# Mixture-of-experts stage: two-column row indices for the gate gather and output scatter, per-half semaphores for the gate gather, expert weights loaded in smaller paced DMAs, and the Vector tile loop unrolled by two

A Trainium2 kernel in raw Bass, reviewed for correctness before it was run.

## The reference

~~~python
import numpy as np
import jax
import jax.numpy as jnp
def _softmax(x, axis=-1):
    return jax.nn.softmax(x, axis=axis)
def _gelu(x):
    return jax.nn.gelu(x, approximate=True)
def _silu(x):
    return jax.nn.silu(x)
def _sigmoid(x):
    return jax.nn.sigmoid(x)
def _layernorm(x, axis=-1, eps=1e-05):
    m = jnp.mean(x, axis=axis, keepdims=True)
    v = jnp.var(x, axis=axis, keepdims=True)
    return (x - m) / jnp.sqrt(v + eps)
def _scatter_add(tgt, idx, src, axis=0):
    return tgt.at[idx].add(src)
def _segment_sum(src, seg, n):
    return jax.ops.segment_sum(src, seg, n)
kernel_name = 'mk_gnn_ffn_d1_gnn_r8_4796fd'
def setup_inputs(seed: int=0):
    np.random.seed(seed)
    _w = jnp.asarray
    def _rec_inputs():
        import jax
        import jax.numpy as jnp
        _gk = jax.random.key(seed)
        x = -8.776e-05 + 1 * jax.random.normal(jax.random.fold_in(_gk, 1), (6250, 512), jnp.float32)
        src = jax.random.randint(jax.random.fold_in(_gk, 2), (100000,), 0, 6250, jnp.int32)
        dst = jax.random.randint(jax.random.fold_in(_gk, 3), (100000,), 0, 6250, jnp.int32)
        _o = jnp.argsort(dst, stable=True)
        src = src[_o]
        dst = dst[_o]
        return (x, src, dst)
    x, src, dst = _rec_inputs()
    def _L0_gnn_setup():
        import jax, jax.numpy as jnp
        import numpy as np
        N, E, D = (1250, 20000, 512)
        def _sage_layer(h, src, dst, W_self, W_neigh, b, n_nodes):
            agg = jax.ops.segment_sum(h[src], dst, num_segments=n_nodes)
            deg = jax.ops.segment_sum(jnp.ones_like(dst, dtype=h.dtype), dst, num_segments=n_nodes)
            h_neigh = agg / jnp.maximum(deg, 1.0)[:, None]
            return jax.nn.relu(h @ W_self + h_neigh @ W_neigh + b)
        key = jax.random.key(seed)
        ks = jax.random.split(key, 8)
        scale = 1.0 / np.sqrt(D)
        return {'feats': jax.random.normal(ks[0], (N, D), dtype=jnp.float32), 'src': jax.random.randint(ks[1], (E,), 0, N, dtype=jnp.int32), 'dst': jax.random.randint(ks[2], (E,), 0, N, dtype=jnp.int32), 'W_self1': jax.random.normal(ks[3], (D, D), dtype=jnp.float32) * scale, 'W_neigh1': jax.random.normal(ks[4], (D, D), dtype=jnp.float32) * scale, 'b1': jnp.zeros((D,), dtype=jnp.float32), 'W_self2': jax.random.normal(ks[5], (D, D), dtype=jnp.float32) * scale, 'W_neigh2': jax.random.normal(ks[6], (D, D), dtype=jnp.float32) * scale, 'b2': jnp.zeros((D,), dtype=jnp.float32)}
    _L0_gnn_all = _L0_gnn_setup()
    _L0_gnn_in = {k: v for k, v in _L0_gnn_all.items() if k in ('W_self1', 'W_neigh1', 'b1', 'W_self2', 'W_neigh2', 'b2')}
    del _L0_gnn_all
    def _L0_ffn_setup():
        import jax, jax.numpy as jnp
        import numpy as np
        EPS = 1e-05
        TOP_K = 2
        def _moe_forward(x, Wg, W1, b1, W2, b2, gamma, beta):
            B, S, D = x.shape
            xf = x.reshape(-1, D)
            logits = xf @ Wg
            topv, topi = jax.lax.top_k(logits, TOP_K)
            gate_w = jax.nn.softmax(topv, axis=-1)
            h = jax.nn.relu(jnp.einsum('td,edh->teh', xf, W1) + b1[None])
            y = jnp.einsum('teh,ehd->ted', h, W2) + b2[None]
            mu = jnp.mean(y, axis=-1, keepdims=True)
            var = jnp.mean((y - mu) ** 2, axis=-1, keepdims=True)
            y = (y - mu) / jnp.sqrt(var + EPS) * gamma[None] + beta[None]
            y_sel = jnp.take_along_axis(y, topi[:, :, None], axis=1)
            out = jnp.sum(gate_w[:, :, None] * y_sel, axis=1)
            return out.reshape(B, S, D)
        key = jax.random.key(seed)
        ks = jax.random.split(key, 8)
        B, S, D, H, E = (4, 256, 512, 512, 8)
        sd = lambda fan_in: 1.0 / np.sqrt(fan_in)
        x = jax.random.normal(ks[0], (B, S, D), dtype=jnp.float32)
        Wg = jax.random.uniform(ks[1], (D, E), jnp.float32, -sd(D), sd(D))
        W1 = jax.random.uniform(ks[2], (E, D, H), jnp.float32, -sd(D), sd(D))
        b1 = jax.random.uniform(ks[3], (E, H), jnp.float32, -sd(D), sd(D))
        W2 = jax.random.uniform(ks[4], (E, H, D), jnp.float32, -sd(H), sd(H))
        b2 = jax.random.uniform(ks[5], (E, D), jnp.float32, -sd(H), sd(H))
        gamma = jnp.ones((E, D), jnp.float32)
        beta = jnp.zeros((E, D), jnp.float32)
        return {'x': x, 'Wg': Wg, 'W1': W1, 'b1': b1, 'W2': W2, 'b2': b2, 'gamma': gamma, 'beta': beta}
    _L0_ffn_all = _L0_ffn_setup()
    _L0_ffn_in = {k: v for k, v in _L0_ffn_all.items() if k in ('Wg', 'W1', 'b1', 'W2', 'b2', 'gamma', 'beta')}
    del _L0_ffn_all
    return {'x': x, 'src': src, 'dst': dst, 'L0_gnn_W_self1': _L0_gnn_in['W_self1'], 'L0_gnn_W_neigh1': _L0_gnn_in['W_neigh1'], 'L0_gnn_b1': _L0_gnn_in['b1'], 'L0_gnn_W_self2': _L0_gnn_in['W_self2'], 'L0_gnn_W_neigh2': _L0_gnn_in['W_neigh2'], 'L0_gnn_b2': _L0_gnn_in['b2'], 'L0_ffn_Wg': _L0_ffn_in['Wg'], 'L0_ffn_W1': _L0_ffn_in['W1'], 'L0_ffn_b1': _L0_ffn_in['b1'], 'L0_ffn_W2': _L0_ffn_in['W2'], 'L0_ffn_b2': _L0_ffn_in['b2'], 'L0_ffn_gamma': _L0_ffn_in['gamma'], 'L0_ffn_beta': _L0_ffn_in['beta']}
def reference(x, src, dst, L0_gnn_W_self1, L0_gnn_W_neigh1, L0_gnn_b1, L0_gnn_W_self2, L0_gnn_W_neigh2, L0_gnn_b2, L0_ffn_Wg, L0_ffn_W1, L0_ffn_b1, L0_ffn_W2, L0_ffn_b2, L0_ffn_gamma, L0_ffn_beta):
    import jax
    import jax.numpy as jnp
    def _L0_gnn_ref(feats, src, dst, W_self1, W_neigh1, b1, W_self2, W_neigh2, b2):
        import jax, jax.numpy as jnp
        import numpy as np
        N, E, D = (1250, 20000, 512)
        def _sage_layer(h, src, dst, W_self, W_neigh, b, n_nodes):
            agg = jax.ops.segment_sum(h[src], dst, num_segments=n_nodes)
            deg = jax.ops.segment_sum(jnp.ones_like(dst, dtype=h.dtype), dst, num_segments=n_nodes)
            h_neigh = agg / jnp.maximum(deg, 1.0)[:, None]
            return jax.nn.relu(h @ W_self + h_neigh @ W_neigh + b)
        n_nodes = feats.shape[0]
        h = _sage_layer(feats, src, dst, W_self1, W_neigh1, b1, n_nodes)
        h = _sage_layer(h, src, dst, W_self2, W_neigh2, b2, n_nodes)
        return h
    def _L0_ffn_ref(x, Wg, W1, b1, W2, b2, gamma, beta):
        import jax, jax.numpy as jnp
        import numpy as np
        EPS = 1e-05
        TOP_K = 2
        def _moe_forward(x, Wg, W1, b1, W2, b2, gamma, beta):
            B, S, D = x.shape
            xf = x.reshape(-1, D)
            logits = xf @ Wg
            topv, topi = jax.lax.top_k(logits, TOP_K)
            gate_w = jax.nn.softmax(topv, axis=-1)
            h = jax.nn.relu(jnp.einsum('td,edh->teh', xf, W1) + b1[None])
            y = jnp.einsum('teh,ehd->ted', h, W2) + b2[None]
            mu = jnp.mean(y, axis=-1, keepdims=True)
            var = jnp.mean((y - mu) ** 2, axis=-1, keepdims=True)
            y = (y - mu) / jnp.sqrt(var + EPS) * gamma[None] + beta[None]
            y_sel = jnp.take_along_axis(y, topi[:, :, None], axis=1)
            out = jnp.sum(gate_w[:, :, None] * y_sel, axis=1)
            return out.reshape(B, S, D)
        return _moe_forward(x, Wg, W1, b1, W2, b2, gamma, beta)
    x = x + _L0_gnn_ref(_layernorm(x, axis=-1), src, dst, L0_gnn_W_self1, L0_gnn_W_neigh1, L0_gnn_b1, L0_gnn_W_self2, L0_gnn_W_neigh2, L0_gnn_b2)
    x = x + _L0_ffn_ref(_layernorm(x, axis=-1)[None], L0_ffn_Wg, L0_ffn_W1, L0_ffn_b1, L0_ffn_W2, L0_ffn_b2, L0_ffn_gamma, L0_ffn_beta)[0]
    return x
_drawn_inputs = setup_inputs
def setup_inputs(seed=0):
    import zlib
    import numpy as np
    out = dict(_drawn_inputs(seed))
    spreads = {'L0_gnn_b1': (0.0, 0.1),
     'L0_gnn_b2': (0.0, 0.1),
     'L0_ffn_gamma': (1.0, 0.2),
     'L0_ffn_beta': (0.0, 0.1)}
    factors = {}
    for name, (base, spread) in spreads.items():
        noise = np.random.default_rng([zlib.crc32(name.encode()), seed]).standard_normal(out[name].shape)
        drawn = base * np.exp(spread * noise) if base else spread * noise
        out[name] = jnp.asarray(drawn.astype(out[name].dtype))
    for name, factor in factors.items():
        out[name] = (out[name] * factor).astype(out[name].dtype)
    return out
~~~

## The kernel before

This version passed the check below.

Parts that the change does not touch are left out, as marked.

~~~python
from contextlib import ExitStack
import numpy as np
import concourse.bass as bass
from concourse import mybir
F32 = mybir.dt.float32
F32R = mybir.dt.float32r
I32 = mybir.dt.int32
U32 = mybir.dt.uint32
ALU = mybir.AluOpType
ACT = mybir.ActivationFunctionType
AX = mybir.AxisListType
P = 128
N, D, E = 6250, 512, 100000
NE = 8
KC = D // P
NT = -(-N // P)
LAST = N - P
EPS = 1e-5
PACK = 1024
ST = 17
RING = 6
EB, EP = 7, 112
ET = EB * EP
ETP = ET + ST
FAR = 1.0e6
TT = -(-E // P)
SLOTS = 28
FLY = 14
BATCH = 4
assert SLOTS % FLY == 0 and SLOTS % BATCH == 0
LAG = ST + BATCH - 1
assert LAG % BATCH == 0 and SLOTS > LAG + BATCH
SELW = 3
WHOLE = (2, 5, 8, 11, 14)
NSPLIT = ST - len(WHOLE)
NSEL = -(-ST // SELW)
LN_ROWS = 4
LN_CH = -(-N // (P * LN_ROWS))
LN_BUF = 4
LN_IN = 5
LN_LEFT = N - (LN_CH - 1) * P * LN_ROWS
assert 0 < LN_LEFT <= P
EVEN = 96
TE = NT + 1
REGION = TE * P
COLS = NE * TE
DUP = NT * P - N
MID = N // 2
AHEAD = 2
LEAST = 2
YT = 2 * NT + LEAST * NE + 1
TQ = YT + 1
LQ = AHEAD + YT + TE
NB = NE * KC
def start_of(g):
    return min(g * P, LAST)
def build(nc, x, src, dst, w_self1, w_neigh1, b1, w_self2, w_neigh2, b2, Wg, W1, eb1, W2, eb2, gamma, beta, out):
    xn_d = nc.dram_tensor("xn_scratch", (N, D), F32, kind="Internal").ap()
    h1_d = nc.dram_tensor("h1_scratch", (N, D), F32, kind="Internal").ap()
    xn2_d = nc.dram_tensor("xn2_scratch", (N, D), F32, kind="Internal").ap()
    gate_d = nc.dram_tensor("gate_scratch", (N, NE), F32, kind="Internal").ap()
    wsplit_d = nc.dram_tensor("expert_weights_scratch", (NB, P, 2, 2, D), F32, kind="Internal").ap()
    with ExitStack() as ctx:
        def sem(name):
            return ctx.enter_context(nc.semaphore(name))
        def sbc(c, name, shape, dt=F32):
            return c.enter_context(nc.sbuf_tensor(name, shape, dt))
# ... lines 68 to 74 left out
        iota = sb("iota", [P, P])
        srcT = sb("srcT", [P, ETP], I32)
        dstT = sb("dstT", [P, ETP])
        start_col = sb("start_col", [P, NT + 1])
# ... lines 79 to 84 left out
        rsel = sb("rsel", [2, 2])
        rseli = sb("rseli", [2, 2], I32)
        tab_tile = sb("tab_tile", [1, NT], I32)
        tab_need = sb("tab_need", [1, ET // BATCH], I32)
        tab_extra = sb("tab_extra", [1, NT + 1], I32)
        tab_tiles = sb("tab_tiles", [1, NE + 1], I32)
        tab_end = sb("tab_end", [1, 3], I32)
        tab_use = sb("tab_use", [1, TQ], I32)
        rank0 = sb("rank0", [P, NE, TE])
        iota_c = sb("iota_c", [P, COLS])
# ... lines 95 to 97 left out
        tri = sb("tri", [P, NE, NE])
        lstq = sb("lstq", [P, LQ], I32)
        validq = sb("validq", [P, LQ])
        b1T = sb("b1T", [P, NE, KC])
        b1_rows = sb("b1_rows", [NB, P])
        wts_all = sb("wts", [P, 4, 2, KC, D], F32R)
        wts = [wts_all[:, 2 * i:2 * i + 2] for i in range(2)]
        wts_e = wts_all[:].rearrange("p a h k n -> p (a h k n)").rearrange(
            "p (r k h m n) -> p r k h m n", r=2, k=KC, h=2, m=2)
        store_all = sb("store_all", [P, 32, D])
# ... lines 108 to 114 left out
        run = sb("run", [P, NE])
        with ExitStack() as c1:
            ln_in = [store_all[:, i * LN_ROWS:(i + 1) * LN_ROWS] for i in range(LN_IN)]
            ln_out = [store_all[:, LN_IN * LN_ROWS:(LN_IN + 1) * LN_ROWS] if i < 1 else
# ... lines 119 to 123 left out
            ln_b = [sbc(c1, f"ln_b{i}", [P, LN_ROWS]) for i in range(2)]
            ed_i = sbc(c1, "ed_i", [EP, 2, EB, P], I32)
            ed_f = sbc(c1, "ed_f", [EP, 2, EB, P])
            t_max = sbc(c1, "t_max", [EP, EB])
            t_min = sbc(c1, "t_min", [EP, EB])
            tid_i = sbc(c1, "tid_i", [EP, EB], I32)
            tid = sbc(c1, "tid", [EP, EB])
            thr_i = sbc(c1, "thr_i", [P, NT], I32)
            thr = sbc(c1, "thr", [P, NT])
            thr_lo = sbc(c1, "thr_lo", [P, NT])
            thr_hi = sbc(c1, "thr_hi", [P, NT])
            iota_i = sbc(c1, "iota_i", [P, P], I32)
            cmp_m = sbc(c1, "cmp_m", [EP, NT, EB])
            cmp_v = sbc(c1, "cmp_v", [EP, NT, EB])
# ... lines 138 to 153 left out
            need = sbc(c1, "need", [EP, EB])
            rank_i = sbc(c1, "rank_i", [P, NE, TE], I32)
            col_i = sbc(c1, "col_i", [P, COLS], I32)
            part_i = sbc(c1, "part_i", [P, 1], I32)
            part = sbc(c1, "part", [P, 1])
            ecol_i = sbc(c1, "ecol_i", [P, NE, NE], I32)
            erow_i = sbc(c1, "erow_i", [P, NE, NE], I32)
            ecol = sbc(c1, "ecol", [P, NE, NE])
            erow = sbc(c1, "erow", [P, NE, NE])
        with ExitStack() as c2:
            r_hi = sbc(c2, "r_hi", [P, RING, D], F32R)
            r_lo = sbc(c2, "r_lo", [P, RING, D], F32R)
# ... lines 166 to 198 left out
            place = sbc(c2, "place", [P, 2])
            place_i = sbc(c2, "place_i", [P, 2], I32)
            row_i = sbc(c2, "row_i", [P, 2], I32)
            row_f = sbc(c2, "row_f", [P, 2])
            col_f = sbc(c2, "col_f", [P, 2])
            tq_i = sbc(c2, "tq_i", [1, TQ], I32)
            tq = sbc(c2, "tq", [1, TQ])
            ebase_i = sbc(c2, "ebase_i", [P, NE], I32)
            ebase = sbc(c2, "ebase", [P, NE])
        with ExitStack() as c3:
            m_x2, m_y2 = store_all[:, 13:15], store_all[:, 15:17]
            m_h, m_yb, m_n, m_ng = (store_all[:, i] for i in range(4))
            m_hr = store_all[:, 6].rearrange("p (k n) -> p k n", k=KC)
            gbb = store_all[:, 7:13].rearrange("p (r i) d -> p r i d", r=2)
            m_xT = sbc(c3, "m_xT", [P, 2, KC, P], F32R)
            m_hT = sbc(c3, "m_hT", [P, 2, KC, P], F32R)
            m_bst = sbc(c3, "m_bst", [P, 6])
            m_mv = sbc(c3, "m_mv", [P, 2])
            m_std = sbc(c3, "m_std", [P, 1])
            m_r = sbc(c3, "m_r", [P, 1])
            m_rg = sbc(c3, "m_rg", [P, 1])
            m_b = sbc(c3, "m_b", [P, 1])
            m_g = sbc(c3, "m_g", [P, 2 * NE])
            m_gs = sbc(c3, "m_gs", [P, 1])
            idx_x = sbc(c3, "idx_x", [P, 2], I32)
            idx_g = sbc(c3, "idx_g", [P, 1], I32)
            idx_s = sbc(c3, "idx_s", [P, 1], I32)
            nrow = sbc(c3, "nrow", [P, NE])
            valid = sbc(c3, "valid", [P, NE, TE])
            ntile = sbc(c3, "ntile", [P, NE])
            t_tri = sbc(c3, "t_tri", [P, NE, NE])
            tcum = sbc(c3, "tcum", [P, NE])
            t_odd = sbc(c3, "t_odd", [1, 1], I32)
            t_cmp = sbc(c3, "t_cmp", [1, TQ, NE])
            t_e = sbc(c3, "t_e", [1, TQ])
            lst_d = sbc(c3, "lst_d", [P, NE, TE])
            lst_0 = sbc(c3, "lst_0", [P, NE])
            lall = sbc(c3, "lall", [P, NE, TE + 1])
            lst_v = sbc(c3, "lst_v", [P, NE, TE])
            lst = sbc(c3, "lst", [P, NE, TE], I32)
            gap, gexp, gsum, g0, g1 = (store_all[:, 18, i * NT:(i + 1) * NT] for i in range(5))
            gm, gm1 = (store_all[:, 19 + i, 0:NT * NE].rearrange("p (n e) -> p n e", e=NE) for i in range(2))
        ps = ctx.enter_context(nc.psum_tensor("ps", [P, 8, 512], F32))
# ... lines 242 to 274 left out
        s_wst = sem("s_wst")
        s_expert = [sem(f"s_expert{i}") for i in range(2)]
        s_whi = sem("s_whi")
        s_wlo = sem("s_wlo")
# ... lines 279 to 281 left out
        s_gate_st = sem("s_gate_st")
        s_pick = sem("s_pick")
        s_lst = sem("s_lst")
        names = ("iota sel arr slot hi lo seg hix lox segx node rdeg0 rdeg evac aggT aggHi aggLo self selfT selfHi "
                 "selfLo selfUsed dense res store xt bst mv std rstd nmr xn2 xT xTc logit lg mx ix e01 mask both pref "
                 "run prod place oh listed xst").split()
        L = [{n: sem(f"s{l + 1}_{n}") for n in names if (n[:4] != "rdeg" if l else n not in
              ("xt bst mv std rstd nmr xn2 xT xTc logit lg mx ix e01 mask both pref run prod place "
               "oh listed xst").split())} for l in range(2)]
        s_rows = [sem(f"s_rows{k}") for k in range(FLY)]
        s_cnt = sem("s_cnt")
        M = {n: sem(f"m_{n}") for n in ("xT xHi xLo h hc hT hr hHi hLo y yb bst mv std r rg b norm gam out "
                                        "g gs idx idxg idxs scat").split()}
        M["x"] = [sem(f"m_x{i}") for i in range(2)]
        CONST, CONSTV = 23, 25
        SPARE = 6
        PLACE = 5
        TAB_DONE = 36
        NEED_DONE = 34
        EXPERT = 16 * (KC + 3)
        GATED = 8
        STORED = 16 * (NT + 1)
        CNT_DONE = 13
        ENDS = CNT_DONE - 3
        LISTED = 2 * NE + 2
        block = ctx.enter_context(nc.Block())
        def value(eng, cell, top):
            return eng.value_load(cell, min_val=0, max_val=top)
        def all_tiles(eng):
            return eng.value_load(tab_tiles[0:1, NE:NE + 1], min_val=2 * NT, max_val=YT - 2)
        def last_but_one(eng):
            return eng.value_load(tab_end[0:1, 0:1], min_val=2 * NT - 2, max_val=YT - 4)
        def weights_hi(act, n, par):
            act.wait_ge(s_raw, n * 32 + 32)
            for m in range(2):
                act.activation(wts[par][:, m, 0], w_raw[:, m], ACT.Copy).then_inc(s_whi, 1)
        def weights_lo(dve, n, par):
            for m in range(2):
                dve.wait_ge(s_whi, n * 2 + m + 1)
                dve.tensor_tensor(wts[par][:, m, 1], w_raw[:, m], wts[par][:, m, 0].bitcast(F32),
                                  ALU.subtract).then_inc(s_wlo, 1)
        def ln_part(t, c):
# ... lines 324 to 342 left out
        def alone(eng, semaphore, v):
            eng.wait_ge(semaphore, v)
            eng.sem_inc(s_passed, 1)
        def within(v, top):
            return v if isinstance(v, int) else v.with_bounds(min_val=0, max_val=top)
        def layer(eng, step, hooks, table, opening=None, tail=None, loop_end=None, early=None, lead=0, last=0, drain=None):
            back = max([d for fs in hooks.values() for _, d in fs] + [2 if early else 0])
            def tile(g, more={}):
                def cell(t, i):
                    return t[0:1, i:i + 1] if isinstance(g, int) else t[0:1, bass.ds(i, 1)]
                packed = value(eng, cell(table, g), ET * PACK + ET)
                t0, n = within(packed // PACK, ET), within(packed % PACK, ET)
                if opening:
                    opening(g, t0)
                for k in range(ST + 1):
                    for f, d in hooks.get(k, []):
                        if not isinstance(g, int) or g >= max(d, 0):
                            f(g - d)
                    for f in more.get(k, []):
                        f(g - (back + 1))
                    if k < ST:
                        step(k, g, None, t0 + k)
                with eng.If_lt(eng.to_reg(0), eng.to_reg(n)):
                    x0 = value(eng, cell(tab_extra, g), NT * ET)
                    with eng.Fori(0, n) as j:
                        step(ST, g, x0 + j, within(t0 + ST + j, ETP - 1))
                    if loop_end:
                        loop_end(x0 + n)
# ... lines 371 to 374 left out
            if early:
                with eng.Fori(back + 1, back + 1 + NB) as g:
                    tile(g, early)
            with eng.Fori(back + 1 + (NB if early else lead), NT - last) as g:
                tile(g)
            for g in range(NT - last, NT):
                tile(g)
            if drain:
                drain(NT - 1)
            for g in range(NT, NT + back if not drain else NT):
                for k in sorted(hooks):
                    for f, d in hooks[k]:
# ... lines 387 to 409 left out
        def _(sp):
# ... lines 411 to 423 left out
            def load_set(n, wa, wb):
                if not (isinstance(n, int) and n == 0):
                    sp.wait_ge(s_wset, n)
                sp.dma_start(w_raw[:, 0], wa.rearrange("(k p) n -> p k n", p=P)).then_inc(s_raw, 16)
# ... lines 428 to 430 left out
            sp.dma_start(wg_s[:], Wg.rearrange("(k p) e -> p k e", p=P)).then_inc(s_wg, 16)
            sp.dma_start(b1_rows[:], eb1.rearrange("e (k p) -> (e k) p", p=P)).then_inc(s_wg, 16)
            brow = lambda b: b.rearrange("(a n) -> a n", a=1)
            for c in range(LN_CH):
                store_chunk(c)
                if c + LN_IN < LN_CH:
                    load_chunk(c + LN_IN)
                if c == 2:
                    load_set(0, w_neigh1, w_self1)
                    for i, b in enumerate((b1, b2)):
                        sp.dma_start(bias_raw[:, i], brow(b).to_broadcast([2, D])).then_inc(s_brow, 16)
            load_set(1, w_neigh2, w_self2)
            def load_expert(e, par):
                for k in range(KC):
                    sp.dma_start(wts_e[:, par, k].bitcast(F32), wsplit_d[e * KC + k] if isinstance(e, int) else
                                 wsplit_d[bass.ds(e * KC + k, 1)].rearrange("a p h m n -> (a p) h m n")) \
                        .then_inc(s_expert[par], 16)
            def load_rows_of(e, par):
                at = (lambda t: t[e:e + 1]) if isinstance(e, int) else (lambda t: t[bass.ds(e, 1)])
                for i, d in enumerate((eb2, gamma, beta)):
                    sp.dma_start(gbb[:, par, i], at(d).to_broadcast([P, D])).then_inc(s_expert[par], 16)
            def arrived(l, b, j):
                sp.wait_ge(s_rows[j % FLY], (b * (SLOTS // FLY) + j // FLY + 1) * 16 + l * 16 * len(range(j % FLY, TT, FLY)))
                sp.sem_inc(L[l]["arr"], 1)
            def freed(l, b, j):
                S = L[l]
                m = b * (SLOTS // BATCH) + (j - LAG) // BATCH
                packed = value(sp, tab_need[0:1, m:m + 1] if isinstance(m, int) else
                               tab_need[0:1, bass.ds(within(m, ET // BATCH - 1), 1)], NT * (ST + 1) * PACK)
                sp.wait_ge(S["seg"], packed // PACK + RING)
                sp.wait_ge(S["segx"], packed % PACK + 1)
                sp.sem_inc(S["slot"], BATCH)
            def forward(l, b, j):
                arrived(l, b, j)
                if j % BATCH == 0 and (not isinstance(b, int) or b * SLOTS + j >= LAG):
                    freed(l, b, j)
            for l in range(2):
                if l == 1:
                    sp.wait_ge(L[0]["store"], STORED)
                    sp.wait_ge(s_wst, 32 * NB + 1)
                    load_expert(0, 0)
                if l == 0:
                    sp.wait_ge(s_tab, TAB_DONE)
                for j in range(SLOTS):
                    forward(l, 0, j)
                with sp.Fori(1, TT // SLOTS) as b:
                    for j in range(SLOTS):
                        forward(l, b, j)
# ... lines 479 to 484 left out
            sp.wait_ge(L[1]["dense"], NT)
            load_expert(1, 1)
            sp.wait_ge(s_expert[0], EXPERT)
            sp.sem_inc(s_wset, 1)
            sp.wait_ge(s_gate, GATED)
            sp.dma_start(gate_d[0:LAST + DUP, :].rearrange("(n p) e -> p n e", p=P), gm[:, 0:NT - 1, :]) \
                .then_inc(s_gate_st, 16)
            for r in own_rows(NT - 1):
                sp.dma_start(rows_at(gate_d, NT - 1)[r], gm[r, NT - 1, :]).then_inc(s_gate_st, 16)
            sp.wait_ge(s_expert[1], EXPERT)
            sp.sem_inc(s_wset, 1)
            sp.wait_ge(s_cnt, CNT_DONE)
            with sp.Fori(1, NE // 2) as e2:
                for par in range(2):
                    e = e2 * 2 + par
                    q = value(sp, tab_tiles[0:1, bass.ds(within(e - 1, NE), 1)], YT - 1)
                    alone(sp, M["y"], q + 1)
                    alone(sp, M["out"], q + 1)
                    load_expert(e, par)
                    load_rows_of(e, par)
                    alone(sp, s_expert[par], e2 * EXPERT + EXPERT)
                    sp.sem_inc(s_wset, 1)
        @block.gpsimd
        def _(pool):
            k = [0]
            def did(ins, wait=False):
                k[0] += 1
                ins.then_inc(s_const, 1)
                if wait:
                    pool.wait_ge(s_const, k[0])
            did(pool.memset(ed_i[:, 1, EB - 1, :], int(FAR)))
# ... lines 516 to 542 left out
            for l, rows_d in ((0, xn_d), (1, h1_d)):
                S = L[l]
# ... lines 545 to 548 left out
                for t in range(TT):
# ... lines 550 to 552 left out
                        pool.wait_ge(S["slot"], t - SLOTS + BATCH)
                    elif t >= FLY - BATCH and t % BATCH == 0:
                        pool.wait_ge(S["arr"], t - FLY + BATCH)
                    pool.indirect_dma_start(
                        rows[:, t % SLOTS, :], None, rows_d,
                        bass.IndirectOffsetOnAxis(ap=srcT[:, t:t + 1], axis=0)).then_inc(s_rows[t % FLY], 16)
            def column(q):
                return lstq[:, q + AHEAD:q + AHEAD + 1] if isinstance(q, int) else lstq[:, bass.ds(q + AHEAD, 1)]
            def next_rows(q, half, landed):
                if landed is not None:
                    alone(pool, M["x"][half], landed)
                pool.tensor_copy(idx_x[:, half:half + 1], column(q)).then_inc(M["idx"], 1)
            def next_gates(q):
                if not (isinstance(q, int) and q == 0):
                    alone(pool, M["g"], 16 * q)
                pool.tensor_copy(idx_g[:], column(q)).then_inc(M["idxg"], 1)
            def next_places(q):
                if not (isinstance(q, int) and q == 0):
                    alone(pool, M["scat"], 16 * q)
                pool.tensor_copy(idx_s[:], column(q)).then_inc(M["idxs"], 1)
            def gather_x(q, half):
                if not (isinstance(q, int) and q < 2):
                    alone(pool, M["xT"], q - 1)
                alone(pool, M["idx"], q + 1)
                pool.indirect_dma_start(m_x2[:, half], None, xn2_d,
                                        bass.IndirectOffsetOnAxis(ap=idx_x[:, half:half + 1], axis=0)) \
                    .then_inc(M["x"][half], 16)
            def gather_gates(q, half):
                if not (isinstance(q, int) and q < 2):
                    alone(pool, M["gs"], q - 1)
                alone(pool, M["idxg"], q + 1)
                pool.indirect_dma_start(m_g[:, half * NE:(half + 1) * NE], None, gate_d,
                                        bass.IndirectOffsetOnAxis(ap=idx_g[:, 0:1], axis=0)).then_inc(M["g"], 16)
            def scatter(q, half):
                alone(pool, M["idxs"], q + 1)
                alone(pool, M["out"], q + 2)
                pool.indirect_dma_start(out, bass.IndirectOffsetOnAxis(ap=idx_s[:, 0:1], axis=0), m_y2[:, half], None,
                                        compute_op=ALU.add).then_inc(M["scat"], 16)
            def tile_m(q, half, pair):
                gather_x(q + 3, 1 - half)
                gather_gates(q, half)
                if not isinstance(q, int) or q >= 2:
                    next_places(q - 2)
                    scatter(q - 2, half)
                next_rows(q + 4, half, pair * 16 + 32)
                next_gates(q + 1)
            pool.wait_ge(L[1]["store"], STORED)
            pool.wait_ge(L[1]["xst"], STORED)
            pool.wait_ge(s_lst, 2)
            next_rows(0, 0, None)
            gather_x(0, 0)
            next_rows(1, 1, None)
            gather_x(1, 1)
            pool.wait_ge(s_cnt, ENDS)
            places_of = [value(pool, tab_tiles[0:1, e:e + 1], YT - 1) + AHEAD for e in range(1, NE)]
            pool.wait_ge(s_lst, 3)
            for e, c in zip(range(1, NE), places_of):
                pool.wait_ge(s_lst, 2 * e + 1)
                pool.tensor_copy(lstq[:, bass.ds(c, TE)], lst[:, e, :]).then_inc(s_lst, 1)
                pool.wait_ge(s_lst, 2 * e + 2)
                pool.tensor_copy(validq[:, bass.ds(c, TE)], valid[:, e, :]).then_inc(s_lst, 1)
            own = pool.value_load(tab_end[0:1, 1:2], min_val=2 * NT, max_val=YT - 3)
            pool.wait_ge(s_lst, LISTED - 1)
            pool.tensor_copy(lstq[:, bass.ds(own + AHEAD, 1)], lstq[:, bass.ds(own + (AHEAD - 1), 1)]).then_inc(s_lst, 1)
            pool.wait_ge(s_lst, LISTED)
            next_rows(2, 0, 16)
            next_gates(0)
            gather_x(2, 0)
            next_rows(3, 1, 16)
            pool.wait_ge(s_cnt, CNT_DONE)
            qT = all_tiles(pool)
            pool.wait_ge(s_gate_st, 48)
            for q in range(4):
                tile_m(q, q % 2, q // 2)
            with pool.Fori(2, within(qT // 2, YT // 2)) as q2:
                for half in range(2):
                    tile_m(q2 * 2 + half, half, q2)
            qe = last_but_one(pool)
            for half in range(2):
                next_places(qe + half)
                scatter(qe + half, half)
            alone(pool, M["scat"], 16 * (qe + 2))
            for half in range(2):
                alone(pool, M["x"][half], (qe + 6 - 2 * half) // 2 * 16)
        @block.scalar
        def _(act):
            act.wait_ge(s_const, 2)
            full = (EB - 1) * EP * P
            tail_rows = (E - full) // P
            for j, lst in enumerate((src, dst)):
                act.dma_start(ed_i[:, j, 0:EB - 1, :],
                             lst[0:full].rearrange("(b p e) -> p b e", p=EP, e=P)).then_inc(s_edges, 16)
# ... lines 645 to 673 left out
            for l in range(2):
                S = L[l]
# ... lines 676 to 700 left out
                def load_x(n):
                    if not (isinstance(n, int) and n == 0):
                        alone(act, S["res"], n)
                        alone(act, S["xt"], n * 16)
                    act.dma_start(x_t, rows_at(x, n)).then_inc(S["xt"], 16)
                def store_res(n):
                    alone(act, S["res"], n + 1)
                    if not (isinstance(n, int) and n == 0):
                        alone(act, S["store"], n * 16)
                    for r in own_rows(n):
                        act.dma_start(rows_at(res_d, n)[r], res[r]).then_inc(S["store"], 16)
                def store_norm(n):
                    alone(act, S["xn2"], n + 1)
                    if not (isinstance(n, int) and n == 0):
                        alone(act, S["xst"], n * 16)
                    for r in own_rows(n):
# ... lines 717 to 723 left out
                def store_split(b):
                    alone(act, s_wl, b + 2)
                    for h, t in enumerate((w_hi, w_lo)):
                        act.dma_start(wsplit_d[bass.ds(b, 1), :, h].rearrange("a p m n -> (a p) m n"),
                                      t.bitcast(F32)).then_inc(s_wst, 16)
                def loop_end(x1):
# ... lines 730 to 826 left out
            x_hi(0)
            def tile_m(q):
                if not isinstance(q, int) or q >= 1:
                    h_relu(q - 1, 0 if isinstance(q, int) and q <= LEAST else expert_of_last(q))
# ... lines 831 to 850 left out
        def _(dve):
# ... lines 852 to 912 left out
            def tables():
                dve.wait_ge(s_edges, 128)
                t(dve.tensor_copy(ed_f[:, 0], ed_i[:, 0]), wait=False)
                t(dve.tensor_copy(ed_f[:, 1], ed_i[:, 1]))
                t(dve.tensor_reduce(out=t_max[:], in_=ed_f[:, 1], axis=AX.X, op=ALU.max), wait=False)
                t(dve.tensor_reduce(out=t_min[:], in_=ed_f[:, 1], axis=AX.X, op=ALU.min))
                over_g = lambda a: a.unsqueeze(1).to_broadcast([EP, NT, EB])
# ... lines 920 to 928 left out
            def tables2():
                dve.wait_ge(s_tabT, 1)
                t(dve.tensor_reduce(out=first_g[:], in_=ps[0:NT, 4, 0:EP], axis=AX.X, op=ALU.min), wait=False)
                t(dve.tensor_reduce(out=end_g[:], in_=ps[0:NT, 4, P:P + EP], axis=AX.X, op=ALU.max))
                t(dve.tensor_tensor(span_g[:], end_g[:], first_g[:], ALU.subtract))
# ... lines 934 to 991 left out
            for l in range(2):
                S = L[l]
# ... lines 994 to 1132 left out
                def positions(n):
                    dve.wait_ge(S["prod"], n + 1)
                    dve.tensor_reduce(out=place[:], in_=prod[:].rearrange("p j a e -> p j (a e)"), axis=AX.X, op=ALU.add).then_inc(S["place"], 1)
                    dve.tensor_tensor(run[:], run[:], pre_p[:, NE:2 * NE], ALU.add).then_inc(S["run"], 1)
                def whole(n):
# ... lines 1138 to 1142 left out
                def row_float(n):
                    dve.wait_ge(S["place"], n * PLACE + 3)
                    dve.tensor_copy(row_f[:], row_i[:]).then_inc(S["place"], 1)
                def column(n):
                    dve.wait_ge(S["place"], n * PLACE + 4)
                    dve.tensor_tensor(col_f[:], place[:], row_f[:], ALU.subtract).then_inc(S["place"], 1)
# ... lines 1149 to 1181 left out
                else:
# ... lines 1183 to 1187 left out
                    hooks[7].append((row_float, 3))
                    hooks[8].append((column, 3))
                    hooks[16].append((others, 2))
                    hooks[4].append((spares, 3))
                    hooks[9] = [(one_hot(0), 3)]
                    hooks[10] = [(one_hot(1), 3)]
                def listing(n):
                    for f in (whole, row_of, row_float, column, one_hot(0), one_hot(1)):
                        f(n)
                def routing(n):
# ... lines 1198 to 1249 left out
            dve.tensor_copy(validq[:, AHEAD:AHEAD + TE], valid[:, 0, :]).then_inc(s_lst, 1)
            cstep(dve.tensor_reduce(out=ntile[:], in_=valid[0:P], axis=AX.X, op=ALU.add))
            cstep(dve.tensor_scalar(ntile[:], ntile[:], float(LEAST), None, ALU.max))
            cstep(dve.tensor_tensor(t_tri[:], tri[:], over_e(ntile[:]), ALU.mult))
            cstep(dve.tensor_reduce(out=tcum[:], in_=t_tri[:], axis=AX.X, op=ALU.add))
            dve.tensor_copy(tab_end[:, 1:2], tcum[0:1, NE - 1:NE])
            cstep(dve.tensor_copy(t_odd[:], tcum[0:1, NE - 1:NE]))
# ... lines 1257 to 1265 left out
            cstep(dve.tensor_tensor(t_cmp[:], tq[:].unsqueeze(2).to_broadcast([1, TQ, NE]), over_q(tcum[0:1, :]),
                                    ALU.is_ge))
            cstep(dve.tensor_reduce(out=t_e[:], in_=t_cmp[:], axis=AX.X, op=ALU.add))
            dve.tensor_scalar(tab_use[:, 0:1], t_e[:, 0:1], float(PACK), None, ALU.mult)
            cstep(dve.scalar_tensor_tensor(out=tab_use[:, 1:TQ], in0=t_e[:, 1:TQ], scalar=float(PACK),
# ... lines 1271 to 1277 left out
                                  m_hT[:, 0].rearrange("p k n -> p (k n)").bitcast(F32),
                                  ALU.subtract).then_inc(M["hLo"], 1)
            def add_b2(q, e):
                dve.wait_ge(M["y"], q + 2)
                dve.wait_ge(M["norm"], q)
                dve.tensor_tensor(m_yb, my_p, of_expert(0, e), ALU.add).then_inc(M["yb"], 1)
            def m_stats(q):
                alone(dve, M["yb"], q + 1)
                dve.bn_stats(m_bst[:], m_yb).then_inc(M["bst"], 1)
            def m_moments(q):
                alone(dve, M["bst"], q + 1)
                dve.bn_aggr(m_mv[:], m_bst[:]).then_inc(M["mv"], 1)
            def m_gate(q, e):
                alone(dve, M["g"], q * 16 + 16)
                dve.tensor_tensor(m_gs[:], m_g[:, bass.ds(q % 2 * NE + e, 1)],
                                  validq[:, q + AHEAD:q + AHEAD + 1] if isinstance(q, int) else
                                  validq[:, bass.ds(q + AHEAD, 1)], ALU.mult).then_inc(M["gs"], 1)
            def m_scales(q):
                dve.wait_ge(M["std"], q + 1)
                dve.reciprocal(m_r[:], m_std[:]).then_inc(M["r"], 1)
                dve.wait_ge(M["r"], q + 1)
                dve.wait_ge(M["gs"], q + 1)
                dve.tensor_tensor(m_rg[:], m_r[:], m_gs[:], ALU.mult).then_inc(M["rg"], 1)
                dve.wait_ge(M["rg"], q + 1)
                dve.scalar_tensor_tensor(out=m_b[:], in0=m_mv[:, 0:1], scalar=-1.0, in1=m_rg[:],
                                         op0=ALU.mult, op1=ALU.mult).then_inc(M["b"], 1)
            def times_gamma(q, e):
                dve.wait_ge(M["norm"], q + 1)
                dve.tensor_tensor(m_ng, m_n, of_expert(1, e), ALU.mult).then_inc(M["gam"], 1)
            def plus_beta(q, e, sent=None):
                alone(dve, M["gam"], q + 1)
                if not (isinstance(q, int) and q < 2):
                    dve.wait_ge(M["scat"], (q - 1 if sent is None else sent) * 16)
                dve.scalar_tensor_tensor(out=of_half(m_y2, q), in0=of_expert(2, e), scalar=m_gs[:, 0:1], in1=m_ng,
                                         op0=ALU.mult, op1=ALU.add).then_inc(M["out"], 1)
            def expert_before(q):
                cell = tab_use[0:1, q:q + 1] if isinstance(q, int) else tab_use[0:1, bass.ds(q, 1)]
                return within(value(dve, cell, (PACK + 1) * NE) % PACK, NE - 1)
            dve.sem_inc(M["out"], 1)
            qT = all_tiles(dve)
            def tile_m(q):
                two = not isinstance(q, int) or q >= 2
                if two:
                    e = expert_before(q - 1)
                    add_b2(q - 2, e)
                    m_stats(q - 2)
                    m_gate(q - 2, e)
                    m_moments(q - 2)
                if not isinstance(q, int) or q >= 1:
                    h_lo(q - 1)
                if two:
                    m_scales(q - 2)
                    times_gamma(q - 2, e)
                x_lo(q + 1)
                if two:
                    plus_beta(q - 2, e)
            for q in range(4):
                tile_m(q)
            with dve.Fori(4, qT) as q:
                tile_m(q)
            qe = last_but_one(dve)
            sent = dve.value_load(tab_end[0:1, 2:3], min_val=2 * NT - 3, max_val=YT - 5)
            for i in range(2):
                q = qe + i
                e = expert_before(q + 1)
                add_b2(q, e)
                m_stats(q)
                m_gate(q, e)
                m_moments(q)
                if i == 0:
                    h_lo(qe + 1)
                m_scales(q)
                times_gamma(q, e)
                plus_beta(q, e, sent + i)
        @block.tensor
        def _(pe):
            pe.wait_ge(s_const, CONST)
            pe.wait_ge(s_tab, 11)
            pe.transpose(ps[0:NT, 4, 0:EP], first_c[:], ident[0:EP, 0:EP])
            pe.transpose(ps[0:NT, 4, P:P + EP], end_c[:], ident[0:EP, 0:EP]).then_inc(s_tabT, 1)
# ... lines 1358 to 1385 left out
            for l in range(2):
                S = L[l]
                pe.sem_inc(S["seg"], RING)
                pe.sem_inc(S["segx"], 1)
                def opening(g, t0):
                    if not (isinstance(g, int) and g < 2):
                        pe.wait_ge(S["evac"], g - 1)
                def sums(k, g, x, t):
# ... lines 1394 to 1415 left out
                def self_t_t(n):
                    pe.wait_ge(S["self"], n * 16 + 16)
                    pe.wait_ge(S["selfLo"], n)
                    if l == 1 and not (isinstance(n, int) and n < 2):
                        pe.wait_ge(S["xTc"], n - 1)
                    for k in range(KC):
# ... lines 1422 to 1505 left out
                layer(pe, sums, hooks, tab_tile, opening=opening, tail=closing, lead=l, drain=drain)
            def x_t_m(q, half, landed):
                pe.wait_ge(M["x"][half], landed)
                pe.wait_ge(M["xLo"], q)
                for k in range(KC):
# ... lines 1511 to 1526 left out
            def weights_of(e):
                return lambda m: wts_e[:, bass.ds(e % 2, 1), :, :, m, :].rearrange("p r k h n -> p (r h) k n")
            def experts_of(q):
                cell = tab_use[0:1, q:q + 1] if isinstance(q, int) else tab_use[0:1, bass.ds(q, 1)]
# ... lines 1531 to 1533 left out
            x_t_m(0, 0, 16)
            def tile_m(q, half, pair):
                e, e_before = (0, 0) if isinstance(q, int) and q < LEAST else experts_of(q)
                if not isinstance(q, int) or q >= 1:
# ... lines 1538 to 1554 left out
_INS = ['x', 'src', 'dst', 'L0_gnn_W_self1', 'L0_gnn_W_neigh1', 'L0_gnn_b1', 'L0_gnn_W_self2', 'L0_gnn_W_neigh2',
        'L0_gnn_b2', 'L0_ffn_Wg', 'L0_ffn_W1', 'L0_ffn_b1', 'L0_ffn_W2', 'L0_ffn_b2', 'L0_ffn_gamma', 'L0_ffn_beta']
def kernel(**inputs):
# ... lines 1558 to 1561 left out
    for name in _INS:
        a = np.ascontiguousarray(inputs[name])
        arrays[f"in_{name}"] = a
        args.append(nc.dram_tensor(f"in_{name}", a.shape, mybir.dt.from_np(a.dtype), kind="ExternalInput").ap())
    args.append(nc.dram_tensor("out_0", (N, D), F32, kind="ExternalOutput").ap())
# ... lines 1567 to 1570 left out
~~~

## The change

The change takes index preparation off the critical path of the expert tiles on the GpSimd queue. The indices for the gate gather and for the output scatter each get two columns, one per tile parity, so a tile's indices are ready before its DMA is due, and the gate gather gets one semaphore per parity. The wait that keeps accumulating scatters one at a time moves from the index copy to the scatter itself. Expert weights arrive in pieces half the former size, and inside the expert loop each piece lands before the next is issued, so that the small gathers and scatters are not queued behind a large transfer.

~~~diff
--- before.py
+++ after.py
@@ -220,10 +220,10 @@
             m_b = sbc(c3, "m_b", [P, 1])
             m_g = sbc(c3, "m_g", [P, 2 * NE])
             m_gs = sbc(c3, "m_gs", [P, 1])
             idx_x = sbc(c3, "idx_x", [P, 2], I32)
-            idx_g = sbc(c3, "idx_g", [P, 1], I32)
-            idx_s = sbc(c3, "idx_s", [P, 1], I32)
+            idx_g = sbc(c3, "idx_g", [P, 2], I32)
+            idx_s = sbc(c3, "idx_s", [P, 2], I32)
             nrow = sbc(c3, "nrow", [P, NE])
             valid = sbc(c3, "valid", [P, NE, TE])
             ntile = sbc(c3, "ntile", [P, NE])
             t_tri = sbc(c3, "t_tri", [P, NE, NE])
@@ -290,16 +290,17 @@
                "oh listed xst").split())} for l in range(2)]
         s_rows = [sem(f"s_rows{k}") for k in range(FLY)]
         s_cnt = sem("s_cnt")
         M = {n: sem(f"m_{n}") for n in ("xT xHi xLo h hc hT hr hHi hLo y yb bst mv std r rg b norm gam out "
-                                        "g gs idx idxg idxs scat").split()}
+                                        "gs idx idxg idxs scat").split()}
         M["x"] = [sem(f"m_x{i}") for i in range(2)]
+        M["g"] = [sem(f"m_g{i}") for i in range(2)]
         CONST, CONSTV = 23, 25
         SPARE = 6
         PLACE = 5
         TAB_DONE = 36
         NEED_DONE = 34
-        EXPERT = 16 * (KC + 3)
+        EXPERT = 16 * (2 * KC + 3)
         GATED = 8
         STORED = 16 * (NT + 1)
         CNT_DONE = 13
         ENDS = CNT_DONE - 3
@@ -439,13 +440,16 @@
                     load_set(0, w_neigh1, w_self1)
                     for i, b in enumerate((b1, b2)):
                         sp.dma_start(bias_raw[:, i], brow(b).to_broadcast([2, D])).then_inc(s_brow, 16)
             load_set(1, w_neigh2, w_self2)
-            def load_expert(e, par):
+            def load_expert(e, par, landed=None):
                 for k in range(KC):
-                    sp.dma_start(wts_e[:, par, k].bitcast(F32), wsplit_d[e * KC + k] if isinstance(e, int) else
-                                 wsplit_d[bass.ds(e * KC + k, 1)].rearrange("a p h m n -> (a p) h m n")) \
-                        .then_inc(s_expert[par], 16)
+                    for h in range(2):
+                        sp.dma_start(wts_e[:, par, k, h].bitcast(F32), wsplit_d[e * KC + k, :, h] if isinstance(e, int) else
+                                     wsplit_d[bass.ds(e * KC + k, 1), :, h].rearrange("a p m n -> (a p) m n")) \
+                            .then_inc(s_expert[par], 16)
+                        if landed is not None:
+                            alone(sp, s_expert[par], landed + 16 * (2 * k + h + 1))
             def load_rows_of(e, par):
                 at = (lambda t: t[e:e + 1]) if isinstance(e, int) else (lambda t: t[bass.ds(e, 1)])
                 for i, d in enumerate((eb2, gamma, beta)):
                     sp.dma_start(gbb[:, par, i], at(d).to_broadcast([P, D])).then_inc(s_expert[par], 16)
@@ -499,9 +503,9 @@
                     e = e2 * 2 + par
                     q = value(sp, tab_tiles[0:1, bass.ds(within(e - 1, NE), 1)], YT - 1)
                     alone(sp, M["y"], q + 1)
                     alone(sp, M["out"], q + 1)
-                    load_expert(e, par)
+                    load_expert(e, par, e2 * EXPERT)
                     load_rows_of(e, par)
                     alone(sp, s_expert[par], e2 * EXPERT + EXPERT)
                     sp.sem_inc(s_wset, 1)
         @block.gpsimd
@@ -561,16 +565,14 @@
             def next_rows(q, half, landed):
                 if landed is not None:
                     alone(pool, M["x"][half], landed)
                 pool.tensor_copy(idx_x[:, half:half + 1], column(q)).then_inc(M["idx"], 1)
-            def next_gates(q):
-                if not (isinstance(q, int) and q == 0):
-                    alone(pool, M["g"], 16 * q)
-                pool.tensor_copy(idx_g[:], column(q)).then_inc(M["idxg"], 1)
-            def next_places(q):
-                if not (isinstance(q, int) and q == 0):
-                    alone(pool, M["scat"], 16 * q)
-                pool.tensor_copy(idx_s[:], column(q)).then_inc(M["idxs"], 1)
+            def next_gates(q, half, landed):
+                if landed is not None:
+                    alone(pool, M["g"][half], landed)
+                pool.tensor_copy(idx_g[:, half:half + 1], column(q)).then_inc(M["idxg"], 1)
+            def next_places(q, half):
+                pool.tensor_copy(idx_s[:, half:half + 1], column(q)).then_inc(M["idxs"], 1)
             def gather_x(q, half):
                 if not (isinstance(q, int) and q < 2):
                     alone(pool, M["xT"], q - 1)
                 alone(pool, M["idx"], q + 1)
@@ -581,22 +583,25 @@
                 if not (isinstance(q, int) and q < 2):
                     alone(pool, M["gs"], q - 1)
                 alone(pool, M["idxg"], q + 1)
                 pool.indirect_dma_start(m_g[:, half * NE:(half + 1) * NE], None, gate_d,
-                                        bass.IndirectOffsetOnAxis(ap=idx_g[:, 0:1], axis=0)).then_inc(M["g"], 16)
+                                        bass.IndirectOffsetOnAxis(ap=idx_g[:, half:half + 1], axis=0)) \
+                    .then_inc(M["g"][half], 16)
             def scatter(q, half):
+                if not (isinstance(q, int) and q == 0):
+                    alone(pool, M["scat"], 16 * q)
                 alone(pool, M["idxs"], q + 1)
                 alone(pool, M["out"], q + 2)
-                pool.indirect_dma_start(out, bass.IndirectOffsetOnAxis(ap=idx_s[:, 0:1], axis=0), m_y2[:, half], None,
+                pool.indirect_dma_start(out, bass.IndirectOffsetOnAxis(ap=idx_s[:, half:half + 1], axis=0), m_y2[:, half], None,
                                         compute_op=ALU.add).then_inc(M["scat"], 16)
             def tile_m(q, half, pair):
                 gather_x(q + 3, 1 - half)
                 gather_gates(q, half)
+                next_rows(q + 4, half, pair * 16 + 32)
                 if not isinstance(q, int) or q >= 2:
-                    next_places(q - 2)
                     scatter(q - 2, half)
-                next_rows(q + 4, half, pair * 16 + 32)
-                next_gates(q + 1)
+                next_gates(q + 2, half, pair * 16 + 16)
+                next_places(q, half)
             pool.wait_ge(L[1]["store"], STORED)
             pool.wait_ge(L[1]["xst"], STORED)
             pool.wait_ge(s_lst, 2)
             next_rows(0, 0, None)
@@ -615,9 +620,10 @@
             pool.wait_ge(s_lst, LISTED - 1)
             pool.tensor_copy(lstq[:, bass.ds(own + AHEAD, 1)], lstq[:, bass.ds(own + (AHEAD - 1), 1)]).then_inc(s_lst, 1)
             pool.wait_ge(s_lst, LISTED)
             next_rows(2, 0, 16)
-            next_gates(0)
+            next_gates(0, 0, None)
+            next_gates(1, 1, None)
             gather_x(2, 0)
             next_rows(3, 1, 16)
             pool.wait_ge(s_cnt, CNT_DONE)
             qT = all_tiles(pool)
@@ -628,9 +634,8 @@
                 for half in range(2):
                     tile_m(q2 * 2 + half, half, q2)
             qe = last_but_one(pool)
             for half in range(2):
-                next_places(qe + half)
                 scatter(qe + half, half)
             alone(pool, M["scat"], 16 * (qe + 2))
             for half in range(2):
                 alone(pool, M["x"][half], (qe + 6 - 2 * half) // 2 * 16)
@@ -1286,11 +1291,11 @@
                 dve.bn_stats(m_bst[:], m_yb).then_inc(M["bst"], 1)
             def m_moments(q):
                 alone(dve, M["bst"], q + 1)
                 dve.bn_aggr(m_mv[:], m_bst[:]).then_inc(M["mv"], 1)
-            def m_gate(q, e):
-                alone(dve, M["g"], q * 16 + 16)
-                dve.tensor_tensor(m_gs[:], m_g[:, bass.ds(q % 2 * NE + e, 1)],
+            def m_gate(q, e, half, landed):
+                alone(dve, M["g"][half], landed)
+                dve.tensor_tensor(m_gs[:], m_g[:, bass.ds(half * NE + e, 1)],
                                   validq[:, q + AHEAD:q + AHEAD + 1] if isinstance(q, int) else
                                   validq[:, bass.ds(q + AHEAD, 1)], ALU.mult).then_inc(M["gs"], 1)
             def m_scales(q):
                 dve.wait_ge(M["std"], q + 1)
@@ -1314,15 +1319,15 @@
                 cell = tab_use[0:1, q:q + 1] if isinstance(q, int) else tab_use[0:1, bass.ds(q, 1)]
                 return within(value(dve, cell, (PACK + 1) * NE) % PACK, NE - 1)
             dve.sem_inc(M["out"], 1)
             qT = all_tiles(dve)
-            def tile_m(q):
+            def tile_m(q, half, pair):
                 two = not isinstance(q, int) or q >= 2
                 if two:
                     e = expert_before(q - 1)
                     add_b2(q - 2, e)
                     m_stats(q - 2)
-                    m_gate(q - 2, e)
+                    m_gate(q - 2, e, half, pair * 16)
                     m_moments(q - 2)
                 if not isinstance(q, int) or q >= 1:
                     h_lo(q - 1)
                 if two:
@@ -1331,19 +1336,20 @@
                 x_lo(q + 1)
                 if two:
                     plus_beta(q - 2, e)
             for q in range(4):
-                tile_m(q)
-            with dve.Fori(4, qT) as q:
-                tile_m(q)
+                tile_m(q, q % 2, q // 2)
+            with dve.Fori(2, within(qT // 2, YT // 2)) as q2:
+                for half in range(2):
+                    tile_m(q2 * 2 + half, half, q2)
             qe = last_but_one(dve)
             sent = dve.value_load(tab_end[0:1, 2:3], min_val=2 * NT - 3, max_val=YT - 5)
             for i in range(2):
                 q = qe + i
                 e = expert_before(q + 1)
                 add_b2(q, e)
                 m_stats(q)
-                m_gate(q, e)
+                m_gate(q, e, i, qe // 2 * 16 + 16)
                 m_moments(q)
                 if i == 0:
                     h_lo(qe + 1)
                 m_scales(q)
~~~

## The check

The check is the build for the chip, then a run in the instruction-level simulator with its race detector on. The run must end, and the outputs must be finite and agree with the reference within bounds. The ways it can end:

A. it passes
B. a data race: two accesses to the same memory (SBUF, PSUM or DRAM) that nothing orders, a PSUM bank conflict among them
C. a semaphore race: a wait that different increments can meet, or an increment or clear that is not ordered with a wait and can change what the wait sees
D. deadlock or hang: instructions wait on each other for ever, whether the build finds the cycle, the simulator stops, or the run times out
E. NaN or inf turns up in an output or on the way
F. wrong values: finite, but they differ from the reference by more than the check allows
G. a read of memory that was never written or still holds another tile's data, or an access out of bounds
H. the build refuses the kernel: no space, an operand or instruction that the hardware rules do not allow, or a check of the builder such as low-precision accumulation
I. the chip stops the program with an error

## The review, before the run

**Scatter indices, `idx_s`.** The writer is the Pool copy in `next_places(q, half)`. The reader is the indirect DMA in `scatter(q, half)`, through `ap=idx_s[:, half:half + 1]`.
- Read after write is covered by `alone(pool, M["idxs"], q + 1)`.
- Write after read is the doubtful direction. The old `next_places` waited for `M["scat"] >= 16 * q` before it overwrote the single column. The new one has no wait.
- `tile_m(q)` ends with `scatter(q - 2, half)`, `next_gates(q + 2, half, ...)`, `next_places(q, half)`. The scatter and the copy use the same column.

With numbers: tile 0 writes column 0 for tile 0, and tile 1 writes column 1. Tile 2 waits `scat >= 0`, which asks for nothing, and issues `scatter(0, 0)` from column 0. Then `next_places(2, 0)` overwrites column 0. Reuse needs `scat >= 16`, and nothing in tile 2 asks for that.

In general, `scatter(q - 2)` waits for `scat >= 16 * (q - 2)`, which proves scatters up to q-3 landed. The copy needs q-2 landed, `16 * (q - 1)`. That wait appears only in the next tile's scatter, one tile too late.

The instruction between them waits on `M["g"][half]`. That shows gate gather q landed; it was issued before this scatter and says nothing about it. `M["out"]` and `M["idxs"]` are met before the scatter is issued.

Program order on Pool is weak cover. The Trainium skill, "DMA: Bandwidth & Descriptors", gives the completion semaphore as the ordering available for a DMA. "GPSIMD Engine Reference" says consecutive Pool instructions are not a barrier between cores. The code itself waits for landing before it rewrites `idx_x` and `idx_g`. The remaining hope is a checker that counts the index read as finished at issue.

**Gate indices, `idx_g`.** `next_gates(q + 2, half, pair * 16 + 16)` waits for gather q, which is number pair+1 on that half. Safe. Columns 0 and 1 are filled before the loop.

**`M["g"][half]`.** At most one gather per half is in flight. In `tile_m(q)`, `m_gate(q - 2)` needs (pair-1+1)*16 = `pair * 16`, as written. The tail needs `qe // 2 * 16 + 16` with halves 0 and 1, since `qe` is even. Safe.

**`m_g`.** `gather_gates(q)` still waits for `gs >= q - 1`, so gate q-2 has been consumed. Safe.

**`M["scat"]` and `out`.** Each scatter waits for all earlier ones, so accumulating writes stay in sequence. `plus_beta` still waits `(q - 1) * 16` before reusing a half of `m_y2`. The tail issues the last two scatters with indices written in the last two tiles. Safe.

**`idx_x`.** `next_rows(q + 4, half, pair * 16 + 32)` only moved ahead of the scatter. It waits for gather q+2, issued one tile earlier. Safe.

**Expert weights.** There are 2*4 weight DMAs and 3 row DMAs per expert, so `EXPERT` is 176. In trip `e2`, `landed = e2 * EXPERT` is the count already reached on that parity. The eight paced waits reach landed+128, and the three row loads bring landed+176, the final wait. Source `[bass.ds(...), :, h]` and destination `wts_e[:, par, k, h]` are both 128 x 2 x 512. `store_split` already uses the same source view. Safe.

**Vector loop.** Tiles 0 to 3 are unrolled, then pairs 2 to `qT // 2`. `qT` is even, since Pool already iterates this way. The same tiles are visited once each. Column indices stay within `TQ` = 116 and `LQ` = 167.

**Deadlock.** The reordered Pool body adds only waits on DMAs already issued. The paced SP waits depend only on their own DMA. No cycle found.

**Space, semaphores and numerics.** Two 4-byte columns and one semaphore are added. The reused SBUF still falls inside `r_hi`/`r_lo`, finished by then. Arithmetic is unchanged.

The least trusted place is `next_places(q, half)` after `scatter(q - 2, half)`.

Chances: A 0.18, B 0.73, C 0.02, D 0.02, E 0.005, F 0.025, G 0.005, H 0.01, I 0.005.

Forecast: B

## The result

The version failed with a data race.

~~~text
RaceCondition: Single-core race (core 0)
WRITE(idx_s) without proper synchronization with prior op READ(idx_s) that updates m_scat to 16, but this WRITE only waited on m_scat >= 0.
Prior Instruction I-6844 :  PL DMACopy out=[dt.float32@out_0_set:[[512, 6250], [1, 512]]] in=[dt.float32@store_all_set+7680:[[16384, 128], [1, 512]], dt.int32@idx_s_set:[[2, 128], [1, 1]], R[Pool_last_index_6842]] queue=qPoolDynamic mode=Copy oob_is_err=True cce_op=AluOpType.add single_packet=False ant_dge_precooked=False  update:S[m_scat]+=16
Current Instruction I-6848 :  PL TensorCopy out=[dt.int32@idx_s_set:[[2, 128], [1, 1]]] in=[dt.int32@lstq_set+4:[[167, 128], [1, 1]]]  update:S[m_idxs]++1
~~~

## The repair

A later version passed the same check. Against the failing version:

~~~diff
--- before.py
+++ after.py
@@ -593,20 +593,21 @@
                 alone(pool, M["out"], q + 2)
                 pool.indirect_dma_start(out, bass.IndirectOffsetOnAxis(ap=idx_s[:, half:half + 1], axis=0), m_y2[:, half], None,
                                         compute_op=ALU.add).then_inc(M["scat"], 16)
             def tile_m(q, half, pair):
                 gather_x(q + 3, 1 - half)
                 gather_gates(q, half)
                 next_rows(q + 4, half, pair * 16 + 32)
                 if not isinstance(q, int) or q >= 2:
                     scatter(q - 2, half)
-                next_gates(q + 2, half, pair * 16 + 16)
-                next_places(q, half)
+                next_gates(q + 1, 1 - half, None if isinstance(q, int) and q == 0 else pair * 16 + half * 16)
+                if not isinstance(q, int) or q >= 1:
+                    next_places(q - 1, 1 - half)
             pool.wait_ge(L[1]["store"], STORED)
             pool.wait_ge(L[1]["xst"], STORED)
             pool.wait_ge(s_lst, 2)
             next_rows(0, 0, None)
             gather_x(0, 0)
             next_rows(1, 1, None)
             gather_x(1, 1)
             pool.wait_ge(s_cnt, ENDS)
             places_of = [value(pool, tab_tiles[0:1, e:e + 1], YT - 1) + AHEAD for e in range(1, NE)]
@@ -616,32 +617,32 @@
                 pool.tensor_copy(lstq[:, bass.ds(c, TE)], lst[:, e, :]).then_inc(s_lst, 1)
                 pool.wait_ge(s_lst, 2 * e + 2)
                 pool.tensor_copy(validq[:, bass.ds(c, TE)], valid[:, e, :]).then_inc(s_lst, 1)
             own = pool.value_load(tab_end[0:1, 1:2], min_val=2 * NT, max_val=YT - 3)
             pool.wait_ge(s_lst, LISTED - 1)
             pool.tensor_copy(lstq[:, bass.ds(own + AHEAD, 1)], lstq[:, bass.ds(own + (AHEAD - 1), 1)]).then_inc(s_lst, 1)
             pool.wait_ge(s_lst, LISTED)
             next_rows(2, 0, 16)
             next_gates(0, 0, None)
-            next_gates(1, 1, None)
             gather_x(2, 0)
             next_rows(3, 1, 16)
             pool.wait_ge(s_cnt, CNT_DONE)
             qT = all_tiles(pool)
             pool.wait_ge(s_gate_st, 48)
             for q in range(4):
                 tile_m(q, q % 2, q // 2)
             with pool.Fori(2, within(qT // 2, YT // 2)) as q2:
                 for half in range(2):
                     tile_m(q2 * 2 + half, half, q2)
             qe = last_but_one(pool)
-            for half in range(2):
-                scatter(qe + half, half)
+            scatter(qe, 0)
+            next_places(qe + 1, 1)
+            scatter(qe + 1, 1)
             alone(pool, M["scat"], 16 * (qe + 2))
             for half in range(2):
                 alone(pool, M["x"][half], (qe + 6 - 2 * half) // 2 * 16)
         @block.scalar
         def _(act):
             act.wait_ge(s_const, 2)
             full = (EB - 1) * EP * P
             tail_rows = (E - full) // P
             for j, lst in enumerate((src, dst)):
~~~

## Which parts matter

Each of these was run through the same check:

- only the part of the repair at lines 602 to 603 (from `next_gates(q + 2, half, pair * 16 + 16)`) of the failing version: failed with a data race ("RaceCondition: Single-core race (core 0) / READ(idx_g) without proper synchronization with prior op WRITE(idx_g) which is Pool instruction #1622, but this READ is only synchronized with Pool instructions through #1621. / Prior Instruction I-6798 :  PL TensorCopy out=[dt.int32@idx_g_set+1:[[2, 128], [1, 1]]] in=[dt.int32@lstq_set+3:[[167, 128], [1, 1]]]  update:S[m_idxg]++1")
- only the part of the repair at lines 625 to 625 (from `next_gates(1, 1, None)`) of the failing version: read memory that it had not written, or went out of bounds ("RuntimeError: Attempt to read data for sbuf tensor idx_g (id: 141) accessed memory that's potentially conflicting with /   - r_hi (line 67, ")
- only the part of the repair at lines 637 to 638 (from `for half in range(2):`) of the failing version: failed with a data race, as before
- the repair without its part at lines 602 to 603 (from `next_gates(q + 2, half, pair * 16 + 16)`) of the failing version: read memory that it had not written, or went out of bounds ("RuntimeError: Attempt to read data for sbuf tensor idx_g (id: 141) accessed memory that's potentially conflicting with /   - r_hi (line 67, ")
- the repair without its part at lines 625 to 625 (from `next_gates(1, 1, None)`) of the failing version: failed with a data race ("RaceCondition: Single-core race (core 0) / READ(idx_g) without proper synchronization with prior op WRITE(idx_g) which is Pool instruction #1622, but this READ is only synchronized with Pool instructions through #1621. / Prior Instruction I-6798 :  PL TensorCopy out=[dt.int32@idx_g_set+1:[[2, 128], [1, 1]]] in=[dt.int32@lstq_set+3:[[167, 128], [1, 1]]]  update:S[m_idxg]++1")
- the repair without its part at lines 637 to 638 (from `for half in range(2):`) of the failing version: deadlocked ("DeadlockException: Deadlock detected! / simulate(): machine quiescent with 5 timeline(s) still parked — deadlock: /   core 0 I-18298: parked on SemWait { wait: SyncWait { sync_type: semaphore, id: 97, ant_name: Some("barrier_Pool_Activation_PE_DVE_SP_release"), wait_mode: sem_ge_imm, wait_value: Some(1), wait_reg: None }, receive_overhead_ns: 4 }")

## Why

**The fault.** In the failing version the end of the Pool's `tile_m(q, half, pair)` runs, in code order, `scatter(q - 2, half)`, then `next_gates(q + 2, half, pair * 16 + 16)`, then `next_places(q, half)`. The scatter is an indirect DMA that reads its destination rows from `idx_s[:, half:half + 1]`. The copy in `next_places` overwrites that same column. The old `next_places` waited on `M["scat"]` before its copy. The change moved that wait into `scatter` and left the copy with none.

**The arithmetic.** Before `next_places(q, half)` the last reader of the column is scatter q-2. It is known to have landed only when `m_scat` reaches 16 * (q - 1). The newest scat wait on Pool is the one inside `scatter(q - 2, half)`, for 16 * (q - 2), which covers scatters up to q-3. From tile 2 on, the copy is one scatter short. The wait on `M["g"][half]` between them concerns a gate gather, not the scatter.

**The message.** The first case is tile 2, one of the four unrolled tiles.
- `scatter(0, 0)` skips its scat wait, because q is the integer 0. It reads column 0 of `idx_s`, takes its data from `store_all` at 7680 = 15 * 512, which is `m_y2[:, 0]`, and will bring `m_scat` to 16.
- `next_places(2, 0)` then copies `lstq` column 2 + `AHEAD` = 4 into column 0. The message shows `lstq_set+4` as the input and says the write "only waited on m_scat >= 0".

**What removes it.** The repair ends tile q with `next_places(q - 1, 1 - half)`. From tile 3 on, that column was last read by scatter q-3, and `scatter(q - 2, half)`, earlier in the same tile, has just waited for 16 * (q - 2). That wait is exactly the proof that scatter q-3 landed. This is a cure: a completion semaphore orders the read before the write, and no extra wait is added.

The tail has to follow. Tiles 1 to qT-1 now write places 0 to qT-2, which is `qe`, so place `qe + 1` is left over. The repair writes it between the last two scatters. `scatter(qe, 0)` waits for 16 * `qe`, which proves that the last reader of column 1 landed. Without this part the run deadlocked. By count, the last scatter waits for `M["idxs"]` at `qe + 2`, only `qe + 1` copies came before it, and no `next_places` follows it in code. The printed line names only a barrier wait, so this reading comes from the count.

**What the part runs show.** The gate lines were already ordered: `next_gates(q + 2, half, ...)` waited for gather q on its own half. The repair shifts them to q+1 and drops the early `next_gates(1, 1, None)`, and these two edits must go together.
- With the shift but the early call kept, column 1 of `idx_g` is written twice. `gather_gates(1, 1)` waits for `M["idxg"]` at 2, which the two early copies already meet, so the third copy (from `lstq_set+3`, column 1) races with the read.
- With the early call dropped but no shift, `next_gates(2, 0, ...)` brings the count to 2, and the gather reads column 1 before any write. The simulator reports bytes that conflict with `r_hi`.
- The tail part alone left the original race in place.

**What is not settled.** Lines 602 to 603 hold the gate and place edits together, so no run shows the place edit and the tail without the gate edits. By the code those two should suffice (not run). A simpler repair would wait for `M["scat"]` at 16 * (q - 1) before the copy when q is at least 2 (not run). It would stall Pool on the scatter it has just issued.

## On a chip

It may do harm: if the copy lands before the scatter's indices have been read, some of tile q-2's rows would be added to tile q's rows of `out`. The Trainium skill's "GPSIMD Engine Reference" says that a pair of Q7 cores generates the descriptors of such a DMA and that consecutive Pool instructions are not a barrier between cores, so queue order should not be relied on as protection. No page or run shows when the index column is read, so actual damage is not shown.

## The review in hindsight

The review named the fault and the letter. The step that decided it was comparing what had been waited for with what reuse needs: "`scatter(q - 2)` waits for `scat >= 16 * (q - 2)`, which proves scatters up to q-3 landed. The copy needs q-2 landed, `16 * (q - 1)`." It also worked out tile 2, which is the case in the tool's message, and ruled out the gate wait as accidental cover.

One detail is loose. "Tile 2 waits `scat >= 0`" is not in the code: for the integer 0 `scatter` emits no scat wait at all. The conclusion is the same.

It left open whether the checker counts the index read as finished at issue. The run closed that: the read stays open until the DMA's own semaphore increment. Its clearance of `idx_g` as written is consistent with the runs, where faults on `idx_g` appear only when half of the gate edit is applied.

## What to carry to other kernels

When a wait moves from the write of a DMA's index buffer to the DMA itself, ask again what orders the next overwrite after the last read. A second column does not by itself order a rewrite: check that the rewrite lies after a wait that covers that column's last reader, and count the completion value needed and the value already waited for. When index preparation is shifted by a tile, change the prologue and the tail with it: here partial shifts gave a duplicate write that raced, a read of a column never written, and a deadlock.
